# A change to a kernel

A Trainium2 kernel in raw Bass for eight cores. Each change is traced through the code before it is run; then its result is given, and at the end why.

## The inputs

From the reference program:

~~~python
kernel_name = 'mk_recurrent_d1_jaxref_1024_9c03bb'
def setup_inputs(seed: int = 0):
    np.random.seed(seed)
    _w = jnp.asarray
    def _L0_attn_setup():
        import jax, jax.numpy as jnp
        import numpy as np
        EMBED_DIM = 1024
        NUM_HEADS = 16
        HEAD_DIM = EMBED_DIM // NUM_HEADS
        BATCH = 2
        SEQ = 2048
        key = jax.random.key(seed)
        ks = jax.random.split(key, 9)
        f16 = jnp.float16
        def w(k):
            return (jax.random.normal(k, (EMBED_DIM, EMBED_DIM), dtype=jnp.float32) * 0.02).astype(f16)
        def b(k):
            return (jax.random.normal(k, (EMBED_DIM,), dtype=jnp.float32) * 0.02).astype(f16)
        hidden = (jax.random.normal(ks[0], (BATCH, SEQ, EMBED_DIM), dtype=jnp.float32) * 0.5).astype(f16)
        return {'hidden_states': hidden, 'wq': w(ks[1]), 'bq': b(ks[2]), 'wk': w(ks[3]), 'bk': b(ks[4]), 'wv': w(ks[5]), 'bv': b(ks[6]), 'wo': w(ks[7]), 'bo': b(ks[8])}
    _L0_attn_in = _L0_attn_setup()
    def _L0_ffn_setup():
        import jax, jax.numpy as jnp
        import numpy as np
        R = 64
        key = jax.random.key(seed)
        k1, k2, k3 = jax.random.split(key, 3)
        B, S, D_IN, D_OUT = (8, 4096, 1024, 1024)
        x = jax.random.normal(k1, (B, S, D_IN), dtype=jnp.float32)
        weight = jax.random.normal(k2, (D_OUT, D_IN), dtype=jnp.float32) * (1.0 / np.sqrt(D_IN))
        disha = jax.random.normal(k3, (R, D_OUT), dtype=jnp.float32) * 0.01
        return {'x': x, 'weight': weight, 'disha': disha}
    _L0_ffn_in = _L0_ffn_setup()
    _d = {
        "L0_attn_hidden_states": _L0_attn_in["hidden_states"],
        "L0_attn_wq": _L0_attn_in["wq"],
        "L0_attn_bq": _L0_attn_in["bq"],
        "L0_attn_wk": _L0_attn_in["wk"],
        "L0_attn_bk": _L0_attn_in["bk"],
        "L0_attn_wv": _L0_attn_in["wv"],
        "L0_attn_bv": _L0_attn_in["bv"],
        "L0_attn_wo": _L0_attn_in["wo"],
        "L0_attn_bo": _L0_attn_in["bo"],
        "L0_ffn_weight": _L0_ffn_in["weight"],
        "L0_ffn_disha": _L0_ffn_in["disha"],
    }
    _x0 = _d["L0_attn_hidden_states"]
    _d["L0_attn_hidden_states"] = jax.random.normal(jax.random.fold_in(jax.random.key(seed), 1), (8, 2048, 1024), dtype=_x0.dtype)
    del _x0
    return _d
~~~

## The kernel

This version passes the check below. Parts that the changes do not touch are left out, as marked.

~~~python
import numpy as np
import concourse.bass as bass
import concourse.mybir as mybir
from concourse.bass_utils import run_bass_kernel_spmd
from contextlib import ExitStack
F32 = mybir.dt.float32
F16 = mybir.dt.float16
AF = mybir.ActivationFunctionType
ALU = mybir.AluOpType
T, E, H, D = 2048, 1024, 16, 64
NP = 128
NTT = T // NP
ECH = E // NP
NTC = 4
NPAIR = H // 2
QW = 32
NPT = 4
LOG_SET = "natural_log_exp_and_others"
EXP_SET = "exp_and_others"
def batches():
    out, u = [], 0
    for tc in range(NTC):
        for p in range(NPAIR):
            for sc in range(0, 4 * tc + 4, 2):
                out.append((tc, p, [(u + i, sc + i, max(0, sc + i - 4 * tc) * NP) for i in range(2)]))
                u += 2
    return out
BS = batches()
UNITS = [(u, tc, p, sc, off) for tc, p, units in BS for u, sc, off in units]
FIRST = {}
LAST = {}
for _b, (_tc, _p, _units) in enumerate(BS):
    FIRST.setdefault((_tc, _p), _b)
    LAST[_tc, _p] = _b
def kq(tc, *pairs):
    return [(k, tc, p) for p in pairs for k in "KQ"]
GSPLIT = 18
def mix(a, b):
    keyed = [((i + 0.5) / len(a), 0, x) for i, x in enumerate(a)] + [((i + 0.5) / len(b), 1, x) for i, x in enumerate(b)]
    return [x for _, _, x in sorted(keyed, key=lambda y: y[:2])]
def tile_order():
    v = {(c, h): [("V", t, h) for t in range(4 * c, 4 * c + 4)] for c in range(NTC) for h in range(2)}
    g = [("G", t, h) for t in range(NTT) for h in range(2)]
    o = [("O", t, h) for t in range(NTT) for h in range(2)]
    out = v[0, 0] + kq(0, 0)
    out += kq(0, 1, 2) + v[0, 1] + kq(0, 3, 4, 5, 6, 7) + v[1, 0] + kq(1, 0, 1)
    out += kq(1, 2) + mix(kq(1, 3) + v[1, 1] + kq(1, 4, 5, 6, 7), g[0:8]) + v[2, 0] + kq(2, 0, 1)
    out += mix(kq(2, 2, 3) + v[2, 1] + kq(2, 4, 5, 6, 7), g[8:10]) + mix(g[10:GSPLIT] + v[3, 0], []) + kq(3, 0, 1)
    out += mix(kq(3, 2, 3) + v[3, 1] + kq(3, 4), g[GSPLIT:]) + kq(3, 5, 6, 7) + o
    return out
PACE = {0: 15.0, 1: 8.5, 2: 7.0, 3: 5.0}
EARLY = [("V", 2, 0), ("V", 3, 0)]
WINDOW = 4
def chunks(t):
    return ECH + (t[0] == "O" and t[1] >= 12)
class Plan:
    def __init__(self):
        self.tiles = tile_order()
        self.order = {e: [] for e in ("PE", "ACT", "DVE", "POOL", "SP")}
        self.free = dict.fromkeys(self.order, 0.0)
        self.done = {}
        self.waiting = {e: [] for e in self.order}
        self.dma_free = self.locked = 0.0
        self.bank = {}
        self.before = {}
        self.number = {}
        self.held = [None] * 8
        self.open = []
        self.next_s = self.next_pv = 0
        self.left = list(range(len(self.tiles)))
        self.chunks = 0
        self.quota, due = [], 0.0
        for tc, p, _ in BS:
# ... lines 74 to 77 left out
    def job(self, engine, token, us, rank, *after):
        self.waiting[engine].append([rank, len(self.waiting[engine]), token, us, list(after)])
    def side_work(self):
        job = self.job
        sizes = {"X": 0.25, "XR": 0.25, "XT": 0.5, "WV": 0.5, "WQK": 0.5, "WL": 0.25, "WO": 2.0, "D2": 0.25,
                 "CST": 0.15, "BV": 0.3, "BO": 0.25, "STO": 0.25}
        self.sizes = sizes
# ... lines 85 to 87 left out
        for tt in range(4, NTT):
# ... lines 89 to 94 left out
        for tt in range(4, NTT):
# ... lines 96 to 98 left out
        for tt in range(NTT):
            if tt >= 12:
                after = kq(3, *range(NPAIR)) + [(k, t, h) for k in "VG" for t in range(12, 16) for h in range(2)]
            elif tt >= 4:
                after = [("ADD", 2 * tt - 8), ("ADD", 2 * tt - 7)]
            else:
                after = [("LNA", 12 + tt)]
            job("SP", ("XR", tt), 0.45, 20, *after)
        for m in range(2 * NTT):
            job("SP", ("STO", m), 0.45, 10, ("ADD", m))
        for tt in range(NTT):
            late = [("Q", tt // 4 - 1, 2 + tt % 4)] if tt >= 8 else []
            job("DVE", ("SA", tt), 0.7, 0.5 if tt < 4 else 20 + tt, ("X", tt), *([("LNA", tt - 2)] if tt >= 2 else []), *late)
            job("DVE", ("STAT", tt), 0.95, 0.5 if tt < 4 else 20 + tt, ("SA", tt))
            if tt < 4:
                job("ACT", ("LNR", tt), 0.65, 0, ("STAT", tt))
            else:
                job("POOL", ("RSTD", tt), 1.0, 0.5, ("STAT", tt))
            job("DVE", ("LNA", tt), 0.6, 0 if tt < 4 else 19 + tt, ("LNR" if tt < 4 else "RSTD", tt),
                *([("T", tt - 2, 1) if tt - 2 < 4 else ("XT", tt - 2)] if tt >= 2 else []))
            if tt < 4:
                job("ACT", ("EVT", tt, 0), 0.62, 0, ("T", tt, 0))
                job("DVE", ("EVT", tt, 1), 0.62, 0, ("T", tt, 1))
        job("ACT", ("SET",), 1.3, 1, ("EVT", 3, 0), ("LNR", 3))
        job("DVE", ("BQ",), 0.2, 0.6, ("CST",), ("LNA", 1))
        job("DVE", ("D2H",), 0.7, 21, ("D2",))
        for i in range(2 * ECH):
            job("DVE", ("WEFF", i), 0.75, 22, ("WL", i), ("D2H",))
        for b, (tc, p, units) in enumerate(BS):
            for u, sc, off in units:
                job("ACT", ("E", u), 0.2 + 2 * (512 - off) * 0.835e-3, 2 + u * 1e-4, ("S", u),
                    *([("PV", b - NPT)] if b >= NPT else [("SET",)]))
                if sc >= 4 * tc:
                    job("POOL", ("MASK", u), 0.72, u * 1e-4, ("E", u))
        for k in range(32):
            tc, p = k // 8, k % 8
            rank = -1 + k * 1e-3
            job("DVE", ("N1", k), 0.7, rank, ("PV", LAST[tc, p]))
            job("DVE", ("N2", k), 0.85, rank, ("N1", k))
            job("DVE", ("N3", k), 0.68, rank, ("N2", k))
            job("DVE", ("N4", k), 0.72, rank, ("N3", k))
        g_before = []
        for n, t in enumerate(self.tiles):
            kind, i, j = t
            if kind in "KQV":
                if kind in "KQ" and i == 0:
                    job("ACT", ("EV",) + t, 0.66, 1 + n * 1e-3, t, ("BQ",))
                else:
                    job("DVE", ("EV",) + t, 0.75, n * 1e-3, t, *([("BV",)] if kind == "V" else []))
            elif kind == "G":
                job("ACT", ("TH", i, j), 0.64, 1 + n * 1e-3, t, *g_before[-2:-1])
                job("DVE", ("GM", i, j), 0.72, n * 1e-3, ("TH", i, j))
                g_before.append(("GM", i, j))
            else:
                m = 2 * i + j
                if m < 24:
                    job("DVE", ("OM", m), 0.72, n * 1e-3, t, ("BO",), *([("STO", m - 4)] if m >= 4 else [("EV", "Q", 3, 7)]))
                    job("DVE", ("OG", m), 0.72, n * 1e-3, ("OM", m), ("GM", i, j))
                    job("DVE", ("ADD", m), 0.72, n * 1e-3, ("OG", m), ("XR", i))
                else:
                    job("DVE", ("OM", m), 0.72, n * 1e-3, t, ("GM", i, j), ("EV", "Q", 3, 7))
                    job("DVE", ("ADD", m), 0.72, n * 1e-3, ("OM", m), ("XR", i))
    def ready(self, after):
        t = 0.0
        for a in after:
            if a not in self.done:
                return None
            t = max(t, self.done[a])
        return t
    def pick(self, engine):
        best, first = None, None
        known = []
        for at, w in enumerate(self.waiting[engine]):
            t = self.ready(w[4])
            if t is not None:
                t = max(t + 0.08, self.free[engine])
                known.append((t, w[0], w[1], at))
                first = t if first is None else min(first, t)
        for t, rank, nth, at in known:
            if t <= first + 0.02 and (best is None or (rank, nth) < best[:2]):
                best = (rank, nth, at)
        return (first, best[2]) if best else None
    def tile_needs(self, t, ec):
        kind, i, j = t
        half = ec // 4
        if kind == "V":
            return [("EVT", i, half) if i < 4 else ("XT", i), ("WV", j, half)]
        if kind in "KQ":
            return [("EVT", x, half) if x < 4 else ("XT", x) for x in range(4 * i, 4 * i + 4)] + [("WQK", 8 * i + j)]
        if kind == "G":
            return [("EVT", i, half) if i < 4 else ("XT", i), ("WEFF", 2 * ECH - 1)]
        e = ec - (i >= 12)
        return [("WO",), ("N4", 8 * (i // 4) + e)] if e >= 0 else [("BO",)]
    def pe_choices(self):
        out = []
        now = self.free["PE"]
        def add(rank, what, on, after, slack):
            t = self.ready(after)
            if t is not None:
                out.append((max(now, t + slack), rank, what, on))
        taken = {self.bank[x] for x, _ in self.open}
        n, half = divmod(self.number.get("T", 0), 2)
        if n < 4:
            add(0, "T", (n, half), [("LNA", n), ("CST",)] + ([("EVT", n - 2, half)] if n >= 2 else []), 0.1)
        b = self.next_s
        if b < len(BS):
# ... lines 205 to 207 left out
            if b:
                after += [("E", u) for u, _, _ in BS[b - 1][2]]
                if all(a in self.done for a in after):
                    early = min(0.225, self.done[after[-1]] - self.done[after[-2]])
            add(1 if self.chunks >= self.quota[b] else 4, "S", b, after, 0.1 - early)
        b = self.next_pv
        if b < len(BS):
            tc, p, units = BS[b]
            after = [("MASK" if sc >= 4 * tc else "E", u) for u, sc, _ in units]
            after += [("EV", "V", sc, p // 4) for _, sc, _ in units]
            if b == FIRST[tc, p] and 8 * tc + p:
                after.append(("N4", 8 * tc + p - 1))
            elif b == 0:
                after += [("EV",) + t for t in EARLY]
            add(2, "PV", b, after, 0.2)
        for n, ec in self.open:
            add(3, "MM", n, self.tile_needs(self.tiles[n], ec), 0.1)
        for place, n in enumerate(self.left[:WINDOW]):
            t = self.tiles[n]
# ... lines 227 to 229 left out
            for k in banks:
                if k not in taken:
# ... lines 232 to 234 left out
                    if 2 <= k < 6:
                        after.append(("E", len(UNITS) - 1))
                    if t[0] == "G" and t[1] < 13 and t[1] > 0:
                        c = (t[1] - 1) // 4
                        after += [x for x in kq(c, *range(8))] + [(w, t[1] - 1, h) for w in "VG" for h in range(2)]
                    add(3.5 + place * 0.02 + k * 0.002, "NEW", (n, k), after, 0.1)
        return out
    def pe_run(self, start, what, on):
# ... lines 243 to 248 left out
        elif what == "S":
            o.append(("S", on))
            us = 0.11
            for u, _, off in BS[on][2]:
                us += (512 - off) / 2400
                self.done["S", u] = start + us + 0.15
            self.free["PE"] = start + us + 0.11
# ... lines 256 to 282 left out
    def walk(self):
        while True:
# ... lines 285 to 314 left out
            else:
                self.done[token] = start + us
        assert not any(self.waiting.values()), {e: w[:3] for e, w in self.waiting.items()}
        assert not self.left and self.next_pv == len(BS) and not self.open
def build_program():
    nc = bass.Bass("TRN2", target_bir_lowering=False)
    plan = Plan()
    TILES = plan.tiles
    x_d = nc.dram_tensor("x", [T, E], F16, kind="ExternalInput").ap()
    wqk_d = nc.dram_tensor("wqk", [NPAIR, NP, 2 * ECH * NP], F16, kind="ExternalInput").ap()
    wv_d = nc.dram_tensor("wv", [2, NP, ECH, 512], F16, kind="ExternalInput").ap()
    wo_d = nc.dram_tensor("wo", [NP, ECH, E], F16, kind="ExternalInput").ap()
    wT_d = nc.dram_tensor("wT", [E, E], F32, kind="ExternalInput").ap()
    disha_d = nc.dram_tensor("disha", [64, E], F32, kind="ExternalInput").ap()
    bv_d = nc.dram_tensor("bv", [NP, E], F16, kind="ExternalInput").ap()
    bo_d = nc.dram_tensor("bo", [NP, E], F16, kind="ExternalInput").ap()
    cst_d = nc.dram_tensor("cst", [NP, 2 * NP + 2 * ECH], F16, kind="ExternalInput").ap()
    out_d = nc.dram_tensor("out", [T, E], F32, kind="ExternalOutput").ap()
    base = (nc.sbuf_base + 31) // 32 * 32
    top = nc.sbuf_top
    used = 0
    def at(name, shape, dtype, off=None):
        nonlocal used
        per = int(np.prod(shape[1:])) * mybir.dt.size(dtype)
        if off is None:
            off = used
            used += (per + 31) // 32 * 32
        assert base + off + per <= top, (name, off, per, top - base)
        return nc.alloc_sbuf_tensor_at(name, shape, dtype, offset=base + off)
    KT = at("KT", [NP, ECH, T], F16)
    V = at("V", [NP, NTT, E], F16)
    XG = at("XG", [NP, NTT + 1, ECH, NP], F16)
    o_QA = used
    QA = [at(f"QA{i}", [NP, ECH, 512], F16) for i in range(NTC - 1)]
# ... lines 349 to 356 left out
    PT = at("PT", [NP, NPT, 2, 2, 512], F16)
# ... lines 358 to 362 left out
    R = at("R", [NP, 512], F32)
# ... lines 364 to 382 left out
    D2 = at("D2", [NP, E], F32, o_QA + 2 * 8192 + 4096)
    xb = [at(f"xb{i}", [NP, 512], F32, o_wv + 8192 + 2048 * i) for i in range(4)]
    xb += [at(f"xb{4 + i}", [NP, 512], F32, o_wqk + 2048 * i if i < 6 else o_QA + 2048 * (i - 6)) for i in range(8)]
    def out_buffer(m):
        return xb[m % 4] if m < 24 else xb[4 + m - 24]
    def gate(tt, h):
        if tt < 13:
            return XG[:, tt, 4 * h:4 * h + 4, :].rearrange("p a b -> p (a b)")
        return (xn[0], xn[1], G15)[tt - 13][:, h * 512:(h + 1) * 512]
    def residual(tt):
        return XG[:, tt + 1, :, :].rearrange("p a b -> p (a b)") if tt >= 12 else xin[tt % 4][:]
    def keys(tc, ec):
        return XG[:, 4 * tc + 1:4 * tc + 5, ec, :]
    def nth(engine, kind):
        return {t[1:]: i + 1 for i, t in enumerate(x for x in plan.order[engine] if x[0] == kind)}
    n_ev = {k: {t[2:]: i + 1 for i, t in enumerate(x for x in plan.order["DVE"] if x[0] == "EV" and x[1] == k)} for k in "KQV"}
    n_eva = {t[1:]: i + 1 for i, t in enumerate(x for x in plan.order["ACT"] if x[0] == "EV")}
    n_gm, n_om, n_th = nth("DVE", "GM"), nth("DVE", "OM"), nth("ACT", "TH")
    n_mask, n_og = nth("POOL", "MASK"), nth("DVE", "OG")
    n_st = {t: i + 1 for i, t in enumerate(x for x in plan.order["DVE"] if x[0] in ("SA", "STAT"))}
    n_add = {m: v for (m,), v in nth("DVE", "ADD").items()}
    ends = [x[1] for x in plan.order["PE"] if x[0] == "MM" and x[2] == chunks(TILES[x[1]]) - 1]
    n_tile = {TILES[n]: i + 1 for i, n in enumerate(ends)}
    last_use = max(v for (k, i, j), v in n_tile.items() if k in "KQ" and i == 3 or k in "VG" and i >= 12)
    by_th = [t[1:] for t in plan.order["ACT"] if t[0] == "TH"]
    by_om = [t[1] for t in plan.order["DVE"] if t[0] == "OM"]
    assert [t[1:] for t in plan.order["DVE"] if t[0] == "GM"] == by_th
    assert by_om == list(range(2 * NTT))
    with ExitStack() as ctx:
        e = ctx.enter_context
        PSS = e(nc.psum_tensor("PSS", [NP, 4, 512], F32))
        PSO = e(nc.psum_tensor("PSO", [NP, 512], F32))
        PSR = e(nc.psum_tensor("PSR", [NP, 512], F32))
        PSF = e(nc.psum_tensor("PSF", [NP, 2, 512], F32))
        sem = lambda n: e(nc.semaphore(n))
        s_con, s_bv, s_bo, s_d2 = (sem(n) for n in ("s_con", "s_bv", "s_bo", "s_d2"))
        s_wv = [[sem(f"s_wv{h}{i}") for i in range(2)] for h in range(2)]
        s_wo = sem("s_wo")
        s_wqk = [sem(f"s_wqk{i}") for i in range(3)]
        s_wt = [sem(f"s_wt{i}") for i in range(2)]
        s_x = [sem(f"s_x{i}") for i in range(4)]
        s_xl = [sem(f"s_xl{i}") for i in range(4)]
        s_xt = [sem(f"s_xt{i}") for i in range(4)]
        s_cst, s_d2h, s_weff, s_bqk = sem("s_cst"), sem("s_d2h"), sem("s_weff"), sem("s_bqk")
        s_st, s_mv, s_ln, s_rstd, s_xn = (sem(n) for n in ("s_st", "s_mv", "s_ln", "s_rstd", "s_xn"))
        s_ve, s_rstdp = sem("s_ve"), sem("s_rstdp")
        s_t, s_evt = sem("s_t"), [sem(f"s_evt{i}") for i in range(2)]
        s_tile = sem("s_tile")
        s_ev = {k: sem(f"s_ev{k}") for k in "VKQ"}
        s_th, s_gm, s_om = sem("s_th"), sem("s_gm"), sem("s_om")
        s_s, s_exp, s_mask, s_pv = sem("s_s"), sem("s_exp"), sem("s_mask"), sem("s_pv")
        s_n1, s_n2a, s_n2b, s_n2c, s_n3, s_nrm = (sem(n) for n in ("s_n1", "s_n2a", "s_n2b", "s_n2c", "s_n3", "s_nrm"))
        s_og, s_addv, s_eva = sem("s_og"), sem("s_addv"), sem("s_eva")
        s_out = [sem(f"s_out{i}") for i in range(4)]
        s_outlast = sem("s_outlast")
        block = e(nc.Block())
        def ps(n):
            b = plan.bank[n]
            return PSF[:, b, :] if b < 2 else PSS[:, b - 2, :] if b < 6 else (PSO, PSR)[b - 6][:]
        psT = [PSS.ap().bitcast(F16)[:, i, 0:512] for i in range(4)]
        tri2 = bass.AP(cst.ap().tensor, cst.ap().offset + NP, [list(cst.ap().ap[0]), [0, 2], [1, NP]])
        @block.sync
        def sync_program(sp):
            for t in plan.order["SP"]:
                if t[0] == "X":
                    tt = t[1]
                    if tt >= 4:
                        sp.wait_ge(s_xn, tt - 3)
                    sp.dma_start(out=xin[tt % 4][:], in_=x_d[tt * NP:(tt + 1) * NP, :]).then_inc(s_x[tt % 4], 16)
                elif t[0] == "CST":
                    sp.dma_start(out=cst[:], in_=cst_d).then_inc(s_con, 16)
                elif t[0] == "BV":
                    sp.dma_start(out=bvb[:], in_=bv_d).then_inc(s_bv, 16)
                elif t[0] == "WV":
                    _, h, i = t
                    sp.dma_start(out=wv[:, h, 4 * i:4 * i + 4], in_=wv_d[h][:, 4 * i:4 * i + 4]).then_inc(s_wv[h][i], 16)
                elif t[0] == "WQK":
                    c = t[1]
                    if c >= 3:
                        sp.wait_ge(s_tile, max(n_tile[k, (c - 3) // 8, (c - 3) % 8] for k in "KQ"))
                    sp.dma_start(out=wqk[c % 3][:], in_=wqk_d[c % 8].rearrange(
                        "p (a e o) -> p a e o", a=2, e=ECH)).then_inc(s_wqk[c % 3], 16)
                elif t[0] == "D2":
                    sp.dma_start(out=D2[0:64, :], in_=disha_d).then_inc(s_d2, 16)
                    sp.dma_start(out=D2[64:128, :], in_=disha_d).then_inc(s_d2, 16)
                elif t[0] == "WL":
                    i, ec, h = t[1], t[1] // 2, t[1] % 2
                    if i >= 2:
                        sp.wait_ge(s_weff, i - 1)
                    sp.dma_start(out=wbuf[h][:], in_=wT_d[ec * NP:(ec + 1) * NP, h * 512:(h + 1) * 512]).then_inc(s_wt[h], 16)
                elif t[0] == "XT":
                    tt = t[1]
                    sp.wait_ge(s_xn, tt + 1)
                    sp.dma_start_transpose(out=XG[:, tt + 1, :, :], in_=xn[tt % 2][:]).then_inc(s_xt[tt % 4], 16)
                elif t[0] == "WO":
                    sp.wait_ge(s_tile, max(n_tile["G", NTT - 1, h] for h in range(2)))
                    sp.dma_start(out=wo[:], in_=wo_d).then_inc(s_wo, 16)
                elif t[0] == "BO":
                    sp.wait_ge(s_ev["V"], 2 * NTT)
                    sp.dma_start(out=bob[:], in_=bo_d).then_inc(s_bo, 16)
                elif t[0] == "XR":
                    tt = t[1]
                    if tt >= 12:
                        sp.wait_ge(s_tile, last_use)
                        sp.dma_start(out=residual(tt), in_=x_d[tt * NP:(tt + 1) * NP, :]).then_inc(s_xl[tt - 12], 16)
                        continue
                    if tt < 4:
                        sp.wait_ge(s_xn, 12 + tt + 1)
                    else:
                        sp.wait_ge(s_addv, max(n_add[2 * (tt - 4) + h] for h in range(2)))
                    sp.dma_start(out=xin[tt % 4][:], in_=x_d[tt * NP:(tt + 1) * NP, :]).then_inc(s_x[tt % 4], 16)
                elif t[0] == "STO":
                    m = t[1]
                    tt, h = m // 2, m % 2
                    sp.wait_ge(s_addv, n_add[m])
                    sp.dma_start(out=out_d[tt * NP:(tt + 1) * NP, h * 512:(h + 1) * 512],
                                 in_=out_buffer(m)[:]).then_inc(s_out[m % 4] if m < 24 else s_outlast, 16)
            for i in range(4):
                sp.wait_ge(s_out[i], 16 * 6)
            sp.wait_ge(s_outlast, 16 * 8)
        @block.tensor
        def tensor_program(pe):
            seen = {}
            def fresh(name, v):
                if seen.get(name, 0) >= v:
                    return False
                seen[name] = v
                return True
            def bank_free(who):
                t = plan.before[who]
                if t is None:
                    return
                if t[0] == "GM":
                    if fresh("gm", n_gm[t[1:]]):
                        pe.wait_ge(s_gm, n_gm[t[1:]])
                elif t[0] == "OM":
                    if fresh("om", n_om[t[1:]]):
                        pe.wait_ge(s_om, n_om[t[1:]])
                else:
                    evicted(*t[1:])
            def evicted(kind, i, j):
                if (kind, i, j) in n_eva:
                    if fresh("eva", n_eva[kind, i, j]):
                        pe.wait_ge(s_eva, n_eva[kind, i, j])
                elif fresh("ev" + kind, n_ev[kind][i, j]):
                    pe.wait_ge(s_ev[kind], n_ev[kind][i, j])
            def tokens(tt, half):
                if tt < 4:
                    if fresh(("evt", half), tt + 1):
                        pe.wait_ge(s_evt[half], tt + 1)
                elif fresh(("xt", tt % 4), 16 * (tt // 4)):
                    pe.wait_ge(s_xt[tt % 4], 16 * (tt // 4))
            pe.wait_ge(s_con, 16)
            for i in range(28):
                pe.matmul(PSS[:, i % 4, 0:NP], eye, eye, start=True, stop=True)
            for t in plan.order["PE"]:
                if t[0] == "T":
                    _, tt, half = t
                    if half == 0:
                        pe.wait_ge(s_xn, tt + 1)
                    if tt >= 2:
                        tokens(tt - 2, half)
                    for j in range(4 * half, 4 * half + 4):
                        ins = pe.transpose(psT[2 * (tt % 2) + half][:, j % 4 * NP:(j % 4 + 1) * NP], xn[tt % 2][:, j * NP:(j + 1) * NP], eye)
                    ins.then_inc(s_t, 1)
                elif t[0] == "MM":
                    _, n, ec = t
                    kind, i, j = TILES[n]
                    if ec == 0:
                        bank_free(n)
                        if 2 <= plan.bank[n] < 6 and fresh("exp", len(UNITS)):
                            pe.wait_ge(s_exp, len(UNITS))
                        if kind in "KQ":
                            c = 8 * i + j
                            if fresh(("wqk", c % 3), 16 * (c // 3 + 1)):
                                pe.wait_ge(s_wqk[c % 3], 16 * (c // 3 + 1))
                        if kind == "G" and fresh("weff", 2 * ECH):
                            pe.wait_ge(s_weff, 2 * ECH)
                    e = ec - (i >= 12)
                    if kind == "O" and e < 0 and fresh("bo", 16):
                        pe.wait_ge(s_bo, 16)
                    if kind == "O" and e >= 0 and fresh("wo", 16):
                        pe.wait_ge(s_wo, 16)
                    if ec % 4 == 0 and kind in "VG":
                        tokens(i, ec // 4)
# ... lines 568 to 570 left out
                    if kind == "V" and ec % 4 == 0 and fresh(("wv", j, ec), 16):
                        pe.wait_ge(s_wv[j][ec // 4], 16)
                    if kind == "O" and e >= 0 and fresh("nrm", 8 * (i // 4) + e + 1):
                        pe.wait_ge(s_nrm, 8 * (i // 4) + e + 1)
                    if kind == "V":
                        l, r = XG[:, i + 1, ec, :], wv[:, j, ec, :]
# ... lines 577 to 586 left out
                    for q in range(4):
                        ins = pe.matmul(ps(n)[QW * q:QW * q + QW, :], l[:, QW * q:QW * q + QW], r, start=ec == 0, stop=ec == chunks(TILES[n]) - 1)
                    if ec == chunks(TILES[n]) - 1:
                        ins.then_inc(s_tile, 1)
                elif t[0] == "S":
                    tc, p, units = BS[t[1]]
                    if t[1] == FIRST[tc, p]:
                        evicted("K", tc, p)
                        evicted("Q", tc, p)
                    for i, (u, sc, off) in enumerate(units):
                        if u >= 2 and fresh("exp", u - 1):
                            pe.wait_ge(s_exp, u - 1)
                        for h in range(2):
                            ins = pe.matmul(PSS[:, 2 * i + h, off:512],
                                            KT[64 * h:64 * h + 64, p, sc * NP:(sc + 1) * NP],
                                            QA[tc][64 * h:64 * h + 64, p, off:512], start=True, stop=True)
                        ins.then_inc(s_s, 1)
                elif t[0] == "PV":
                    tc, p, units = BS[t[1]]
                    k = 8 * tc + p
                    slot = t[1] % NPT
                    head, tail = t[1] == FIRST[tc, p], t[1] == LAST[tc, p]
                    if t[1] == 0:
                        for tile in EARLY:
                            evicted(*tile)
                    if head and k > 0 and fresh("nrm", k):
                        pe.wait_ge(s_nrm, k)
                    for i, (u, sc, off) in enumerate(units):
                        if sc >= 4 * tc:
                            if fresh("mask", n_mask[u,]):
                                pe.wait_ge(s_mask, n_mask[u,])
                        elif fresh("exp", u + 1):
                            pe.wait_ge(s_exp, u + 1)
                        evicted("V", sc, p // 4)
                        for q in range(4):
                            c = p * NP + QW * q
                            pe.matmul(PSO[QW * q:QW * q + QW, off:512], V[:, sc, c:c + QW], PT[:, slot, i, q // 2, off:512],
                                      start=head and i == 0, stop=tail and i == 1)
                    for h in range(2):
                        for i, (u, sc, off) in enumerate(units):
                            q = 2 * h + (i if tc else 0)
                            ins = pe.matmul(PSR[QW * q:QW * q + QW, off:512], ones[:], PT[:, slot, i, h, off:512],
                                            start=head and (i == 0 or tc > 0), stop=tail and (i == 1 or tc > 0))
                    ins.then_inc(s_pv, 1)
        @block.vector
        def vector_program(dve):
            for t in plan.order["DVE"]:
# ... lines 634 to 650 left out
                elif t[0] == "LNA":
# ... lines 652 to 661 left out
                    dve.tensor_scalar(xn[tt % 2][:], xin[tt % 4][:], mv[tt % 2][:, 0:1], rstd[tt % 2][:],
                                      ALU.subtract, ALU.mult).then_inc(s_xn, 1)
                elif t[0] == "BQ":
                    dve.wait_ge(s_con, 16)
                    dve.tensor_copy(bqk[:], bqk16).then_inc(s_bqk, 1)
                elif t[0] == "D2H":
                    dve.wait_ge(s_d2, 32)
                    dve.tensor_scalar(D2[:], D2[:], 0.5, None, ALU.mult).then_inc(s_d2h, 1)
                elif t[0] == "WEFF":
                    i, ec, h = t[1], t[1] // 2, t[1] % 2
# ... lines 672 to 674 left out
                    dve.wait_ge(s_wt[h], 16 * (ec + 1))
                    dve.scalar_tensor_tensor(Weff[:, ec, c], wbuf[h][:], 0.5, D2[:, c], ALU.mult, ALU.add).then_inc(s_weff, 1)
                elif t[0] == "EV":
                    _, kind, i, j = t
# ... lines 679 to 682 left out
                    if kind == "V":
                        c = slice(j * 512, (j + 1) * 512)
                        dve.tensor_tensor(V[:, i, c], ps(n), bvb[:, c], ALU.add).then_inc(s_ev["V"], 1)
                    elif kind == "K":
                        dve.tensor_scalar(KT[:, j, i * 512:(i + 1) * 512], ps(n), bqk[:, j:j + 1], None,
                                          ALU.add).then_inc(s_ev["K"], 1)
                    else:
                        if i == 2 and j == 0:
                            dve.wait_ge(s_weff, 2 * ECH)
                        dve.tensor_scalar(QA[i][:, j, :], ps(n), bqk[:, 8 + j:9 + j], None, ALU.add).then_inc(s_ev["Q"], 1)
                elif t[0] == "GM":
                    _, tt, h = t
# ... lines 695 to 698 left out
                    dve.scalar_tensor_tensor(gate(tt, h), th[by_th.index((tt, h)) % 2][:], 1.0, ps(n),
                                             ALU.add, ALU.mult).then_inc(s_gm, 1)
                elif t[0] == "OM":
                    m = t[1]
                    tt, h = m // 2, m % 2
# ... lines 704 to 709 left out
                    if m < 24:
                        if m == 0:
                            dve.wait_ge(s_bo, 16)
                        dve.tensor_tensor(out_buffer(m)[:], ps(n), bob[:, h * 512:(h + 1) * 512], ALU.add).then_inc(s_om, 1)
                    else:
                        dve.tensor_tensor(out_buffer(m)[:], ps(n), gate(tt, h), ALU.mult).then_inc(s_om, 1)
                elif t[0] == "OG":
                    m = t[1]
                    dve.wait_ge(s_om, n_om[m,])
                    dve.wait_ge(s_gm, n_gm[m // 2, m % 2])
                    dve.tensor_tensor(out_buffer(m)[:], out_buffer(m)[:], gate(m // 2, m % 2), ALU.mult).then_inc(s_og, 1)
                elif t[0] == "ADD":
                    m = t[1]
                    tt, h = m // 2, m % 2
                    if m < 24:
                        dve.wait_ge(s_og, n_og[m,])
                    else:
                        dve.wait_ge(s_om, n_om[m,])
                    if tt < 12:
                        dve.wait_ge(s_x[tt % 4], 16 * (tt // 4 + 5))
                    else:
                        dve.wait_ge(s_xl[tt - 12], 16)
                    dve.tensor_tensor(out_buffer(m)[:], out_buffer(m)[:], residual(tt)[:, h * 512:(h + 1) * 512], ALU.add).then_inc(s_addv, 1)
                elif t[0] == "N1":
                    k = t[1]
                    dve.wait_ge(s_pv, LAST[k // 8, k % 8] + 1)
                    if k > 0:
                        dve.wait_ge(s_n2b, k)
                    dve.transpose(T1[:], PSR[:]).then_inc(s_n1, 1)
                elif t[0] == "N2":
                    k = t[1]
                    part = lambda q: T1[QW * q:QW * q + QW, :].rearrange("p (j c) -> p j c", c=QW)[:, :, 0]
                    dve.wait_ge(s_n1, k + 1)
                    if k > 0:
                        dve.wait_ge(s_n2c, k)
                    if k < 8:
                        for q in range(4):
                            ins = dve.tensor_copy(S16[QW * q:QW * q + QW, :], part(q // 2 * 2))
                        ins.then_inc(s_n2b, 1)
                    else:
                        for q in range(4):
                            ins = dve.tensor_copy(X16[QW * q:QW * q + QW, :], part(q ^ 1))
                        ins.then_inc(s_n2a, 1)
                        dve.wait_ge(s_n2a, k - 7)
                        every = T1[:].rearrange("p (j c) -> p j c", c=QW)[:, :, 0]
                        dve.tensor_tensor(S16[:], every, X16[:], ALU.add).then_inc(s_n2b, 1)
                    dve.wait_ge(s_n2b, k + 1)
                    if k > 0:
# ... lines 758 to 767 left out
                elif t[0] == "N4":
                    k = t[1]
                    dve.wait_ge(s_n3, k + 1)
                    dve.tensor_tensor(QA[k // 8][:, k % 8, :], PSO[:], R[:], ALU.mult).then_inc(s_nrm, 1)
        @block.scalar
        def scalar_program(act):
            act.preload_act_table_set(LOG_SET)
            act.wait_ge(s_cst, 1)
            for t in plan.order["ACT"]:
                if t[0] == "LNR":
# ... lines 778 to 790 left out
                elif t[0] == "E":
                    u = t[1]
                    _, tc, p, sc, off = UNITS[u]
                    b, i = u // 2, u % 2
                    act.wait_ge(s_s, u + 1)
                    if b >= NPT and i == 0:
                        act.wait_ge(s_pv, b - NPT + 1)
                    act.activation(PT[:, b % NPT, i, :, off:512], PSS[:, 2 * i:2 * i + 2, off:512],
                                   AF.Exp, bias=-2.0, scale=0.125).then_inc(s_exp, 1)
                elif t[0] == "EV":
                    _, kind, i, j = t
# ... lines 802 to 805 left out
                    o = KT[:, j, 0:512] if kind == "K" else QA[0][:, j, :]
                    b = j if kind == "K" else 8 + j
                    act.activation(o, ps(n), AF.Identity, bias=bqk[:, b:b + 1]).then_inc(s_eva, 1)
                elif t[0] == "TH":
                    _, tt, h = t
                    n = TILES.index(("G", tt, h))
                    i = by_th.index((tt, h))
                    act.wait_ge(s_tile, n_tile["G", tt, h])
                    if i >= 2:
                        act.wait_ge(s_gm, i - 1)
                    act.activation(th[i % 2][:], ps(n), AF.Tanh).then_inc(s_th, 1)
        @block.gpsimd
        def gpsimd_program(pool):
            pool.memset(epsc[:], 1e-5).then_inc(s_cst, 1)
            pool.memset(half[:], -0.5)
            pool.memset(part[:], 1.0 / NP)
            pool.memset(ones[:], 1.0).then_inc(s_cst, 1)
            pool.wait_ge(s_cst, 2)
            pool.wait_ge(s_con, 16)
            for t in plan.order["POOL"]:
                if t[0] == "RSTD":
                    tt = t[1]
                    pool.wait_ge(s_mv, tt + 1)
                    pool.wait_ge(s_xn, tt - 1)
                    pool.tensor_tensor(lnv[tt % 2][:], mv[tt % 2][:, 1:2], epsc[:], ALU.add).then_inc(s_ve, 1)
                    pool.wait_ge(s_ve, tt - 3)
                    pool.tensor_tensor(rstd[tt % 2][:], lnv[tt % 2][:], half[:], ALU.pow).then_inc(s_rstdp, 1)
                elif t[0] == "MASK":
                    u = t[1]
                    _, tc, p, sc, off = UNITS[u]
                    pool.wait_ge(s_exp, u + 1)
                    a = PT[:, u // 2 % NPT, u % 2, :, off:off + NP]
                    pool.tensor_tensor(a, a, tri2, ALU.mult).then_inc(s_mask, 1)
    return nc
def make_inputs(inputs):
    f16 = np.float16
    x = np.asarray(inputs["L0_attn_hidden_states"])
    wq = np.asarray(inputs["L0_attn_wq"])
    wk = np.asarray(inputs["L0_attn_wk"])
    wv = np.asarray(inputs["L0_attn_wv"])
    wo = np.asarray(inputs["L0_attn_wo"])
    bq = np.asarray(inputs["L0_attn_bq"])
    bk = np.asarray(inputs["L0_attn_bk"])
    bv = np.asarray(inputs["L0_attn_bv"])
    bo = np.asarray(inputs["L0_attn_bo"])
    w = np.asarray(inputs["L0_ffn_weight"])
    disha = np.asarray(inputs["L0_ffn_disha"])
    def by_pair(a):
        return a.reshape(NPAIR, NP, ECH, NP).transpose(0, 3, 2, 1)
    def by_row(a):
        return np.ascontiguousarray(a.reshape(E, ECH, NP).transpose(2, 1, 0))
    common = dict(
        wqk=np.ascontiguousarray(np.stack([by_pair(wk), by_pair(wq)], axis=2)).reshape(NPAIR, NP, 2 * ECH * NP),
        wv=np.ascontiguousarray(by_row(wv).reshape(NP, ECH, 2, 512).transpose(2, 0, 1, 3)), wo=by_row(wo),
        wT=np.ascontiguousarray(w.T.astype(np.float32)),
        disha=np.ascontiguousarray(disha.astype(np.float32)),
        bv=np.ascontiguousarray(np.broadcast_to(bv.reshape(1, E), (NP, E))),
        bo=np.ascontiguousarray(np.broadcast_to(bo.reshape(1, E), (NP, E))),
        cst=np.ascontiguousarray(np.concatenate([np.eye(NP, dtype=f16), np.triu(np.ones((NP, NP), dtype=f16)),
                                                 bk.reshape(ECH, NP).T, bq.reshape(ECH, NP).T], axis=1)),
    )
    return [dict(x=np.ascontiguousarray(x[b]), **common) for b in range(8)]
def kernel(**inputs):
    in_maps = make_inputs(inputs)
    nc = build_program()
    res = run_bass_kernel_spmd(nc, in_maps, core_ids=list(range(8)))
    return np.stack([res.results[b]["out"] for b in range(8)], axis=0)
~~~

## The check

Each version is built for the chip and then run in the instruction-level simulator with its race detector on. The run must end, and the outputs must be finite and agree with the reference within bounds. A version can fail by a data race, a semaphore race, a deadlock, NaN or inf, wrong values, a read of memory that it has not written, or a refusal by the build. The simulator fills memory that was never written with NaN and refuses most reads of bytes that still belong to an earlier tile.

## Change 1, to the kernel above

~~~diff
--- before.py
+++ after.py
@@ -49,6 +49,7 @@
     out += mix(kq(3, 2, 3) + v[3, 1] + kq(3, 4), g[GSPLIT:]) + kq(3, 5, 6, 7) + o
     return out
 PACE = {0: 15.0, 1: 8.5, 2: 7.0, 3: 5.0}
+ADD_BY_POOL = (24, 26, 28)
 EARLY = [("V", 2, 0), ("V", 3, 0)]
 WINDOW = 4
 def chunks(t):
@@ -129,7 +130,7 @@
                 job("ACT", ("E", u), 0.2 + 2 * (512 - off) * 0.835e-3, 2 + u * 1e-4, ("S", u),
                     *([("PV", b - NPT)] if b >= NPT else [("SET",)]))
                 if sc >= 4 * tc:
-                    job("POOL", ("MASK", u), 0.72, u * 1e-4, ("E", u))
+                    job("DVE", ("MASK", u), 0.25, -2 + u * 1e-4, ("E", u))
         for k in range(32):
             tc, p = k // 8, k % 8
             rank = -1 + k * 1e-3
@@ -157,7 +158,10 @@
                     job("DVE", ("ADD", m), 0.72, n * 1e-3, ("OG", m), ("XR", i))
                 else:
                     job("DVE", ("OM", m), 0.72, n * 1e-3, t, ("GM", i, j), ("EV", "Q", 3, 7))
-                    job("DVE", ("ADD", m), 0.72, n * 1e-3, ("OM", m), ("XR", i))
+                    if m in ADD_BY_POOL:
+                        job("POOL", ("ADD", m), 1.25, 4 + m * 1e-3, ("OM", m), ("XR", i))
+                    else:
+                        job("DVE", ("ADD", m), 0.72, n * 1e-3, ("OM", m), ("XR", i))
     def ready(self, after):
         t = 0.0
         for a in after:
@@ -398,9 +402,9 @@
     n_ev = {k: {t[2:]: i + 1 for i, t in enumerate(x for x in plan.order["DVE"] if x[0] == "EV" and x[1] == k)} for k in "KQV"}
     n_eva = {t[1:]: i + 1 for i, t in enumerate(x for x in plan.order["ACT"] if x[0] == "EV")}
     n_gm, n_om, n_th = nth("DVE", "GM"), nth("DVE", "OM"), nth("ACT", "TH")
-    n_mask, n_og = nth("POOL", "MASK"), nth("DVE", "OG")
+    n_mask, n_og = nth("DVE", "MASK"), nth("DVE", "OG")
     n_st = {t: i + 1 for i, t in enumerate(x for x in plan.order["DVE"] if x[0] in ("SA", "STAT"))}
-    n_add = {m: v for (m,), v in nth("DVE", "ADD").items()}
+    n_add = {m: v for e in ("DVE", "POOL") for (m,), v in nth(e, "ADD").items()}
     ends = [x[1] for x in plan.order["PE"] if x[0] == "MM" and x[2] == chunks(TILES[x[1]]) - 1]
     n_tile = {TILES[n]: i + 1 for i, n in enumerate(ends)}
     last_use = max(v for (k, i, j), v in n_tile.items() if k in "KQ" and i == 3 or k in "VG" and i >= 12)
@@ -432,7 +436,7 @@
         s_th, s_gm, s_om = sem("s_th"), sem("s_gm"), sem("s_om")
         s_s, s_exp, s_mask, s_pv = sem("s_s"), sem("s_exp"), sem("s_mask"), sem("s_pv")
         s_n1, s_n2a, s_n2b, s_n2c, s_n3, s_nrm = (sem(n) for n in ("s_n1", "s_n2a", "s_n2b", "s_n2c", "s_n3", "s_nrm"))
-        s_og, s_addv, s_eva = sem("s_og"), sem("s_addv"), sem("s_eva")
+        s_og, s_addv, s_addp, s_eva = (sem(n) for n in ("s_og", "s_addv", "s_addp", "s_eva"))
         s_out = [sem(f"s_out{i}") for i in range(4)]
         s_outlast = sem("s_outlast")
         block = e(nc.Block())
@@ -494,7 +498,10 @@
                 elif t[0] == "STO":
                     m = t[1]
                     tt, h = m // 2, m % 2
-                    sp.wait_ge(s_addv, n_add[m])
+                    if m in ADD_BY_POOL:
+                        sp.wait_ge(s_addp, n_add[m])
+                    else:
+                        sp.wait_ge(s_addv, n_add[m])
                     sp.dma_start(out=out_d[tt * NP:(tt + 1) * NP, h * 512:(h + 1) * 512],
                                  in_=out_buffer(m)[:]).then_inc(s_out[m % 4] if m < 24 else s_outlast, 16)
             for i in range(4):
@@ -730,6 +737,14 @@
                     else:
                         dve.wait_ge(s_xl[tt - 12], 16)
                     dve.tensor_tensor(out_buffer(m)[:], out_buffer(m)[:], residual(tt)[:, h * 512:(h + 1) * 512], ALU.add).then_inc(s_addv, 1)
+                elif t[0] == "MASK":
+                    u = t[1]
+                    _, tc, p, sc, off = UNITS[u]
+                    if u == 0:
+                        dve.wait_ge(s_con, 16)
+                    dve.wait_ge(s_exp, u + 1)
+                    a = PT[:, u // 2 % NPT, u % 2, :, off:off + NP]
+                    dve.tensor_tensor(a, a, tri2, ALU.mult).then_inc(s_mask, 1)
                 elif t[0] == "N1":
                     k = t[1]
                     dve.wait_ge(s_pv, LAST[k // 8, k % 8] + 1)
@@ -821,7 +836,6 @@
             pool.memset(part[:], 1.0 / NP)
             pool.memset(ones[:], 1.0).then_inc(s_cst, 1)
             pool.wait_ge(s_cst, 2)
-            pool.wait_ge(s_con, 16)
             for t in plan.order["POOL"]:
                 if t[0] == "RSTD":
                     tt = t[1]
@@ -830,12 +844,13 @@
                     pool.tensor_tensor(lnv[tt % 2][:], mv[tt % 2][:, 1:2], epsc[:], ALU.add).then_inc(s_ve, 1)
                     pool.wait_ge(s_ve, tt - 3)
                     pool.tensor_tensor(rstd[tt % 2][:], lnv[tt % 2][:], half[:], ALU.pow).then_inc(s_rstdp, 1)
-                elif t[0] == "MASK":
-                    u = t[1]
-                    _, tc, p, sc, off = UNITS[u]
-                    pool.wait_ge(s_exp, u + 1)
-                    a = PT[:, u // 2 % NPT, u % 2, :, off:off + NP]
-                    pool.tensor_tensor(a, a, tri2, ALU.mult).then_inc(s_mask, 1)
+                elif t[0] == "ADD":
+                    m = t[1]
+                    tt, h = m // 2, m % 2
+                    pool.wait_ge(s_om, n_om[m,])
+                    pool.wait_ge(s_xl[tt - 12], 16)
+                    pool.tensor_tensor(out_buffer(m)[:], out_buffer(m)[:], residual(tt)[:, h * 512:(h + 1) * 512],
+                                       ALU.add).then_inc(s_addp, 1)
     return nc
 def make_inputs(inputs):
     f16 = np.float16
~~~

### Trace

1. The hunks, in order.
 - New constant `ADD_BY_POOL = (24, 26, 28)`.
 - Plan: MASK jobs go from POOL to DVE, 0.25 us, rank `-2 + u * 1e-4`.
 - Plan: ADD 24, 26 and 28 go from DVE to POOL.
 - `n_mask` counts DVE; `n_add` is built from DVE and POOL separately.
 - New semaphore `s_addp`.
 - SP's STO waits on `s_addp` for those three m.
 - DVE gains a MASK branch (PT in place, `tri2`, `s_mask`).
 - POOL loses `pool.wait_ge(s_con, 16)` and its MASK branch, and gains an ADD branch (xb, XG residual, `s_om`, `s_xl`, `s_addp`).

2. Mask counts. `n_mask = nth("DVE", "MASK")` keys `(u,)` to its place among the MASK entries in DVE order, and only the DVE branch now increments `s_mask`. PE waits `pe.wait_ge(s_mask, n_mask[u,])`, so when that value is reached, that unit's mask has completed, even if the masks are not in order of u. First trip: tc=0, p=0, units 0 (sc 0, off 0) and 1 (sc 1, off 128), both masked. A middle trip: tc=1 has sc 0..7, of which 4..7 are masked and 0..3 use `s_exp`. Last batch: tc=3, p=7, sc 14 and 15, off 256 and 384, both masked. The keys PE looks up are exactly those with `sc >= 4 * tc`, which is the plan's own condition. No KeyError and no short count.

3. Is PT ordered on both sides of the mask? ACT writes `PT[:, b % NPT, i, :, off:512]` and increments `s_exp`. DVE waits `dve.wait_ge(s_exp, u + 1)` and rewrites off..off+128 in place. PE waits `s_mask`, which through DVE's wait also covers the unmasked columns. Reuse: for b=4, slot 0, ACT waits `s_pv` >= 1, the end of batch 0's PV, which itself followed the masks of units 0 and 1. DVE's mask for unit 8 follows that exp. Slot i=1 relies on ACT's earlier wait at i=0, ahead of it in the same queue; the exp order is fixed by u through `s_s` and the rank. The chain has no gap.

4. Who writes `cst` before DVE reads `tri2`? The CST DMA raises `s_con` by 16. DVE waits for it only `if u == 0`. Could another unit's mask come earlier in DVE order? MASK needs E, E needs S, S needs K and Q of tc 0, whose ACT eviction jobs name `("BQ",)`, and BQ on DVE does `dve.wait_ge(s_con, 16)`. So every mask in DVE order stands behind a wait on `s_con`, whichever u is first.

5. Legality of the DVE mask. `a` is [128, 2, 128] f16 and `tri2` is `[[row,128],[0,2],[1,128]]`, same shape, both in SBUF starting at partition 0. The Trainium skill's VectorE page gives `tensor_tensor` no two-port mode, so an exact in-place output does not meet the split-half overlap hazard. Both inputs start in the same quadrant, so the hang clause for mixed quadrants does not apply.

6. Can DVE's queue now lock? A mask sits in DVE order after E in the simulated walk, and E depends on S and on PV four batches back. A cycle needs a mask placed ahead of some DVE work on which its own exp depends. The job carries `("E", u)`, and `pick` takes only jobs whose inputs are in `done`; so work that E required (V, K and Q evictions, N4 through PV) was already placed. The real wait is just `s_exp >= u + 1`, the same event. Rank -2 reorders only ready jobs. The body of `walk` is partly left out, so the shared-port bookkeeping it may hold is not judged.

7. The removed POOL wait. `s_con` guarded `cst`, which only the mask read on POOL. RSTD reads `mv`, `epsc`, `lnv`, `half`: `epsc` and `half` come from memsets before `pool.wait_ge(s_cst, 2)`. Did the removed `s_exp` waits protect RSTD's buffers? At tt=4, `s_xn` >= 3 means LNA 2, the last user of `rstd[0]`, is done; `s_mv` >= 5 and `s_ve` >= 1 cover the inputs. At tt=15, `s_xn` >= 14 covers LNA 13, the previous user of slot 1. RSTD carries its own waits; nothing rode on the mask.

8. Pool ADD operands. m=24: tt=12, h=0, `out_buffer` = xb[4], `residual(12)` = XG slot 13. m=26: tt=13, xb[6], XG slot 14. m=28: tt=14, xb[8], XG slot 15. xb is F32, the residual f16, output F32, all SBUF, [128, 512]. The Trainium skill forbids PSUM to GpSimd and no operand is there. A mixed f16/f32 float add is in the ordinary fp32 elementwise path.

9. Who wrote those bytes? xb[m] is written by DVE's OM with `s_om`; POOL waits `n_om[m,]`, and `by_om == range(32)` makes this m+1 (25, 27, 29). XG slots come from the XR DMA on `s_xl[tt - 12]`, full 16, one DMA per semaphore. DVE's ADD 25, 27 and 29 read the other half of the same residual and write xb[5], xb[7] and xb[9]. No overlap. The Pool cores' missing barrier, warned of by the skill, does not matter: successive ADDs touch different buffers and neither reads another's output.

10. Counts of `s_addv` and `s_addp`. DVE has 29 ADDs, counted 1..29; POOL has 3, counted 1..3 in POOL order. STO branches on the same tuple. XR for tt 4..11 waits on `n_add[2 * (tt - 4) + h]`, m from 0 to 15, none on POOL, so its `max` compares only DVE counts. Does anything after m=24 reuse xb[4..11]? `out_buffer` gives each late m its own buffer, so POOL's later completion overwrites nothing. The end waits 16*6 on each `s_out` and 16*8 on `s_outlast`: 24 and 8 stores, unchanged. That also covers POOL's stores.

11. Build asserts. Changed timings could move GM against TH or OM out of 0..31, which the asserts refuse. GM jobs become ready in TH order and ties fall to tile order; OM likewise goes by tile order, with `("STO", m - 4)` possibly delaying one with m < 24. Moving three ADDs starts only after OM 24. Whether an inversion occurs depends on simulated times in partly unseen lines; nothing printed shows one.

12. Forecast: nothing fails in the printed lines. The riskiest new access is POOL's in-place add on xb[4], xb[6] and xb[8] between DVE and the store DMA; `pool.wait_ge(s_om, n_om[m,])` and `sp.wait_ge(s_addp, n_add[m])` close it. The remaining doubt is a schedule assert, a possible build failure only.

Verdict before the run: it passes the check (chance of passing: 88 in 100).

### Result

The version failed with a data race.

~~~text
RaceCondition: Single-core race (core 0)
READ(ones_69) without proper synchronization with prior op WRITE(ones_69) which is Pool instruction #8, but this READ is only synchronized with Pool instructions through #5.
Prior Instruction I-11312 :  PL Memset out=[dt.float16@ones_69_set:[[32, 128], [1, 32]]] mode=Const constant=15360  update:S[s_cst]++1
Current Instruction I-732 :  PE Matmult out=[dt.float32@PSR_set:[[512, 32], [1, 512]]] in=[dt.float16@PT_56_set:[[8192, 128], [1, 512]], dt.float16@ones_69_set:[[32, 128], [1, 32]]] start_tensor_calc=True stop_tensor_calc=False tile_size=(128, 32) tile_position=(0, 0) 
~~~

## Trying a fix

The current instruction is PE's PSR matmul with `ones[:]`; the prior one is Pool #8, the memset of `ones` that raises `s_cst` to 2. The four memsets are therefore #5 to #8, and "through #5" is `epsc`, the first `s_cst` increment, which ACT awaits with `act.wait_ge(s_cst, 1)`. Before the change, `s_mask` came from Pool, behind `pool.wait_ge(s_cst, 2)`, so PE's mask wait at batch 0 also covered `ones`. Moving the `s_mask` increment to DVE removed that cover. PE can wait for `s_cst` at 2 itself. Batch 0's PV precedes every use of `ones`, so one wait there serves all batches and leaves the start-up matmuls, which read only `eye`, free. Another operand that rode on Pool's path, `tri2`, already has DVE's `s_con` wait.

~~~diff
--- before.py
+++ after.py
@@ -615,4 +615,5 @@
                     head, tail = t[1] == FIRST[tc, p], t[1] == LAST[tc, p]
                     if t[1] == 0:
+                        pe.wait_ge(s_cst, 2)
                         for tile in EARLY:
                             evicted(*tile)
~~~

Exactly two increments reach `s_cst`, both from Pool memsets that wait for nothing, so `pe.wait_ge(s_cst, 2)` is reachable and orders the memset of `ones` before every PSR matmul. No buffer, plan entry or count moves. A second fault could still be hidden, in left-out DVE lines or in the three late Pool additions, but their printed waits on `s_om`, `s_xl` and `s_addp` look complete, so a pass is likely. Chance of passing: 91 in 100.

The patched version passed the check.

The pass confirms that PE lacked an order behind the memset of `ones`; the patched version was not run on a chip. The wait cures the fault: it adds a real dependency, and the masks stay on DVE and the three additions on Pool. It gives up only that batch 0's PSO matmuls, which do not read `ones`, also stand behind the memset. The wait could instead precede the first PSR matmul.

## Why change 1 failed

The deciding rule comes from the Trainium skill's pages on the architecture: engines run in parallel and synchronize only through semaphores. In the kernel before the change, the first PV waited for a mask increment that Pool issued after waiting for its own memsets, so a wait meant for `PT` also protected `ones`.

On a chip nothing would hold PE back either. The memset runs very early and the first PV late, so stale `ones` is unlikely, yet only timing prevents it (not run).

The trace in hindsight. Step 7 looked at the right place and closed it wrongly. It asked what the removed Pool code guarded for Pool itself ("RSTD carries its own waits; nothing rode on the mask") and never who downstream relied on the mask's increment coming from Pool. Step 2 noted "only the DVE branch now increments `s_mask`" and checked the count alone, not the change of engine behind it.

The printed code showed it: `ones[:]` appears in PE's PSR matmul, its only printed write is Pool's memset, and the printed PE waits contain no `s_cst`. Step 3 followed PT into PV on PE and did not look at the other operand of the PSR matmul.

Step 12 named the Pool ADD as the riskiest access; the message does not touch it, and the patched version passed with those additions as they were. Its forecast "nothing fails in the printed lines" was false, and so was its claim that the only remaining doubt was a build assert. The possible assert failure of step 11 did not occur: the build went through to a race report.

To carry over. When work that raises a semaphore moves to another engine, list what the old engine read, wrote and waited for before the increment, and check that each later access that was ordered through that increment, directly or through another engine, is still ordered where it conflicts with that work.
